# A change to a kernel

A Trainium2 kernel in Tile for eight cores. Each change is traced through the code before it is run; then its result is given, and at the end why.

## The inputs

From the reference program:

~~~python
kernel_name = 'mk_adaln_ffn_d2_seqx_r8_968af3'
~~~

The reference program's inputs, by name, type and shape, before any split over the cores:

~~~text
x: bfloat16 [32, 128, 128]
cond_512: bfloat16 [32, 64]
L0_cond_weight: bfloat16 [128, 128]
L0_cond_bias: bfloat16 [128]
L0_cond_affine_w: bfloat16 [128, 64]
L0_cond_affine_b: bfloat16 [128]
L0_ffn_Wg: bfloat16 [128, 8]
L0_ffn_W1: bfloat16 [8, 128, 176]
L0_ffn_W2: bfloat16 [8, 128, 176]
L0_ffn_W3: bfloat16 [8, 176, 128]
L0_ffn_Ws1: bfloat16 [128, 352]
L0_ffn_Ws2: bfloat16 [128, 352]
L0_ffn_Ws3: bfloat16 [352, 128]
L1_cond_down_project: bfloat16 [128, 32]
L1_cond_down_gamma: bfloat16 [64, 32]
L1_cond_down_beta: bfloat16 [64, 32]
L1_cond_up_project: bfloat16 [32, 128]
L1_cond_up_gamma: bfloat16 [64, 128]
L1_cond_up_beta: bfloat16 [64, 128]
L1_ffn_ln1_g: bfloat16 [128]
L1_ffn_ln1_b: bfloat16 [128]
L1_ffn_w_qkv: bfloat16 [128, 384]
L1_ffn_b_qkv: bfloat16 [384]
L1_ffn_w_o: bfloat16 [128, 128]
L1_ffn_b_o: bfloat16 [128]
L1_ffn_ln2_g: bfloat16 [128]
L1_ffn_ln2_b: bfloat16 [128]
L1_ffn_gate_w: bfloat16 [128, 8]
L1_ffn_gate_b: bfloat16 [8]
L1_ffn_W1: bfloat16 [8, 128, 512]
L1_ffn_b1: bfloat16 [8, 512]
L1_ffn_W2: bfloat16 [8, 512, 128]
L1_ffn_b2: bfloat16 [8, 128]
~~~

## The kernel

This version passes the check below.

~~~python
import functools
import numpy as np
import ml_dtypes
from contextlib import ExitStack
from concourse import bass, mybir
from concourse.libnrt import (TRN2_NUM_CORES_PER_NODE, PhysicalAddress, get_dma_mask_from_physical,
                              logical_to_physical_core_id)
F32 = mybir.dt.float32
BF16 = mybir.dt.bfloat16
ALU = mybir.AluOpType
ACT = mybir.ActivationFunctionType
AX = mybir.AxisListType
ALL = ("core_a", "core_b", "hbm")
def input_shard_spec():
    return {"x": (ALL, None, None), "cond_512": (ALL, None)}
def _const_table():
    p = np.arange(128)
    ident = np.eye(128, dtype=np.float32)
    fold = np.eye(128, dtype=np.float32)
    fold[127, :] = -1.0
    ejc = np.stack([np.where(p % 32 == 8 * j, -1.0, 0.0) for j in range(4)], axis=1)
    mask = np.stack([((p % 32) // 8 == j).astype(np.float32) for j in range(4)], axis=1)
    sel = np.zeros((128, 128), np.float32)
    for e in range(8):
        sel[e, 16 * e:16 * e + 16] = 1.0 / 16.0
    last = np.stack([(p != 127).astype(np.float32), (p == 127).astype(np.float32)], axis=1)
    return (ident.astype(ml_dtypes.bfloat16),
            np.concatenate([fold, ejc, mask, last, sel], axis=1).astype(ml_dtypes.bfloat16))
@functools.cache
def _phys(node_id_4):
    return [logical_to_physical_core_id(lg, node_id_4, trn_type="TRN2") for lg in range(TRN2_NUM_CORES_PER_NODE)]
def send_to_first(tc, cc, sem, every, mine):
    for arm in tc.SwitchCoreId([mybir.EngineType.Pool]):
        rank = arm.logical % 8
        phys = _phys(arm.node_id_4)
        first = (arm.logical - rank) % TRN2_NUM_CORES_PER_NODE
        dst = phys[first]
        pa = PhysicalAddress.from_phys(dst)
        cc.remote_dma(every[:, rank, :], mine, remote_sem=sem, pid=pa.pnc, routing_id=pa.rid,
                      dma_engine_mask=get_dma_mask_from_physical(phys[first + rank], dst))
        if rank == 0:
            total = sum(get_dma_mask_from_physical(phys[first + r], dst).bit_count() for r in range(8))
            cc.wait_inc(sem, total, acquire=[every])
def after(tc, inst, prev):
    tc.add_manual_dep(inst.ins, prev.ins.name,
                      mybir.DependencyInfo(mybir.DependencyClass.NoSync, mybir.DependencyReason.DATA),
                      reason="queue order")
def ahead(tc, g, n=150):
    with tc.high_priority(offset=n):
        next(g, None)
def drain(*gens):
    for g in gens:
        for _ in g:
            pass
def weave(a, b, na=1, nb=1):
    live = [a, b]
    while live:
        for g, n in ((a, na), (b, nb)):
            if g in live:
                for _ in range(n):
                    if next(g, StopIteration) is StopIteration:
                        live.remove(g)
                        break
def kernel(tc, ins, outs):
    nc = tc.nc
    V, S, G, T, Y = nc.vector, nc.scalar, nc.gpsimd, nc.tensor, nc.sync
    out = outs[0]
    itab, ctab = [nc.inline_tensor(a, name=n) for a, n in zip(_const_table(), ("itab", "ctab"))]
    with ExitStack() as es:
        P1 = es.enter_context(tc.tile_pool(name="persist", bufs=1))
        W = es.enter_context(tc.tile_pool(name="work", bufs=2))
        H3 = es.enter_context(tc.tile_pool(name="hid", bufs=6))
        PM = es.enter_context(tc.tile_pool(name="psm", bufs=6, space=bass.MemoryType.PSUM))
        PC = es.enter_context(tc.tile_pool(name="psacc", bufs=1, space=bass.MemoryType.PSUM))
        def pt(name, shape, dt=BF16):
            return P1.tile(shape, dt, name=name)
        def wt(name, shape, dt=BF16):
            return W.tile(shape, dt, name=name, tag=name)
        def psm(shape, dt=F32):
            return PM.tile(list(shape), dt, name="m", tag="m")
        def row(name):
            return ins[name].rearrange("(o c) -> o c", o=1)
        def col(name):
            return ins[name].rearrange("(c o) -> c o", o=1)
        accs = [PC.tile([128, 256], F32, name=f"acc{h}") for h in range(2)]
        identt = pt("identt", [128, 128])
        consts = pt("consts", [128, 266])
        cond = pt("cond", [4, 64])
        aw = pt("aw", [128, 64])
        wc = pt("wc", [128, 128])
        xtok = pt("xtok", [128, 4, 128])
        cA = pt("cA", [128, 2])
        cB = pt("cB", [128, 8])
        wg = pt("wg", [128, 8])
        ws1 = pt("ws1", [128, 384])
        ws2 = pt("ws2", [128, 384])
        ws3 = pt("ws3", [128, 3, 128])
        w1a = pt("w1a", [128, 8, 176])
        w2a = pt("w2a", [128, 8, 176])
        w3 = pt("w3", [128, 11, 128])
        dp = pt("dp", [128, 32])
        up = pt("up", [32, 128])
        everyA = pt("everyA", [128, 8, 256])
        everyB = [pt(f"everyB{s}", [128, 8, 128]) for s in range(2)]
        gb = pt("gb", [128, 320])
        wqkv = pt("wqkv", [128, 384])
        wo = pt("wo", [128, 128])
        bo_row = pt("bo_row", [1, 128])
        condT = pt("condT", [128, 4])
        wu = pt("wu", [128, 4, 128])
        bor = pt("bor", [128, 128])
        ones1 = pt("ones1", [128, 128])
        acts = [pt(f"act{h}", [128, 256]) for h in range(2)]
        gw = pt("gw", [128, 8])
        grow = pt("grow", [128, 8])
        m1 = pt("m1", [128, 8, 512])
        m2 = pt("m2", [128, 32, 128])
        b2 = pt("b2", [8, 128])
        Y.dma_start(out=cond[:], in_=ins["cond_512"][:, :])
        S.dma_start(out=aw[:], in_=ins["L0_cond_affine_w"][:, :])
        Y.dma_start(out=identt[:], in_=itab[:, :])
        S.dma_start(out=wc[:], in_=ins["L0_cond_weight"][:, :])
        G.dma_start(out=cA[:, 0:1], in_=col("L0_cond_affine_b"))
        G.dma_start(out=cA[:, 1:2], in_=col("L0_cond_bias"))
        xv = ins["x"].rearrange("s l c -> l s c")
        for h in range(2):
            Y.dma_start(out=xtok[:, 2 * h:2 * h + 2, :], in_=xv[:, 2 * h:2 * h + 2, :])
        Y.dma_start(out=ws1[:, 0:352], in_=ins["L0_ffn_Ws1"][:, :])
        Y.dma_start(out=ws2[:, 0:352], in_=ins["L0_ffn_Ws2"][:, :])
        for h in range(2):
            for w, n in ((w1a, "L0_ffn_W1"), (w2a, "L0_ffn_W2")):
                Y.dma_start(out=w[:, 4 * h:4 * h + 4, :], in_=ins[n][4 * h:4 * h + 4].rearrange("e c h -> c e h"))
        G.dma_start(out=wg[:], in_=ins["L0_ffn_Wg"][:, :])
        G.dma_start(out=gb[0:64, 0:32], in_=ins["L1_cond_down_gamma"][:, :])
        G.dma_start(out=gb[0:64, 32:64], in_=ins["L1_cond_down_beta"][:, :])
        G.dma_start(out=gb[0:64, 64:192], in_=ins["L1_cond_up_gamma"][:, :])
        for i, n in enumerate(["L1_ffn_ln1_g", "L1_ffn_ln1_b", "L1_ffn_ln2_g", "L1_ffn_ln2_b"]):
            Y.dma_start(out=cB[:, i:i + 1], in_=col(n))
        Y.dma_start(out=ws3[:, 0:2, :], in_=ins["L0_ffn_Ws3"][0:256, :].rearrange("(c p) k -> p c k", p=128))
        Y.dma_start(out=ws3[0:96, 2, :], in_=ins["L0_ffn_Ws3"][256:352, :])
        Y.dma_start(out=w3[:], in_=ins["L0_ffn_W3"].rearrange("e h k -> (e h) k").rearrange("(p c) k -> p c k", c=11))
        Y.dma_start(out=consts[:], in_=ctab[:, :])
        Y.dma_start(out=cB[:, 4:7], in_=ins["L1_ffn_b_qkv"].rearrange("(k c) -> c k", k=3))
        Y.dma_start(out=wqkv[:], in_=ins["L1_ffn_w_qkv"][:, :])
        Y.dma_start(out=wo[:], in_=ins["L1_ffn_w_o"][:, :])
        ident = identt[:]
        fold = consts[:, 0:128]
        ejc = consts[:, 128:132]
        sel8 = consts[0:8, 138:266]
        zeros = pt("zeros", [128, 128])
        V.memset(zeros[:], 0.0)
        warm = pt("warm", [128, 2], F32)
        S.activation(warm[:], zeros[:, 0:2], ACT.Silu)
        nhalf = pt("nhalf", [128, 4], F32)
        V.memset(nhalf[:], -0.5)
        V.memset(condT[64:128, :], 0.0)
        V.memset(ones1[:], 0.0)
        for r in (0, 32, 64):
            V.memset(ones1[r:r + 1, :], 1.0)
        V.memset(ws1[:, 352:384], 0.0)
        V.memset(ws2[:, 352:384], 0.0)
        V.memset(ws3[96:128, 2, :], 0.0)
        V.memset(gb[64:128, :], 0.0)
        V.memset(grow[:], 0.0)
        for t in (everyA, *everyB):
            V.memset(t[:], 0.0)
        with tc.high_priority(offset=-3000):
            for _ in range(36):
                T.matmul(accs[0][:, 0:128], zeros[:], zeros[:], start=True, stop=True)
        tr_ps = psm([128, 2, 128], BF16)
        T.transpose(tr_ps[0:64, 1, 0:4], cond[:], ident[0:4, 0:4])
        T.transpose(tr_ps[0:64, 0, :], aw[:], ident)
        wc_ps = psm([128, 128], BF16)
        T.transpose(wc_ps[:], wc[:], ident)
        awT = pt("awT", [64, 128])
        wT = pt("wT", [128, 128])
        wT2 = pt("wT2", [128, 128])
        V.tensor_copy(condT[0:64, :], tr_ps[0:64, 1, 0:4])
        V.tensor_copy(awT[:], tr_ps[0:64, 0, :])
        S.activation(wT2[:], wc_ps[:], ACT.Square)
        cAf = pt("cAf", [128, 2], F32)
        V.tensor_copy(cAf[:], cA[:])
        st_ps = psm([128, 8])
        T.matmul(st_ps[:, 0:4], awT[:], condT[0:64, :], start=True, stop=True)
        sT = pt("sT", [128, 4], F32)
        V.tensor_scalar(sT[:], st_ps[:, 0:4], 0.125, cAf[:, 0:1], ALU.mult, ALU.add)
        s2 = pt("s2", [128, 4])
        V.tensor_tensor(s2[:], sT[:], sT[:], ALU.mult)
        V.tensor_copy(wT[:], wc_ps[:])
        d_ps = psm([128, 8])
        T.matmul(d_ps[:, 0:4], wT2[:], s2[:], start=True, stop=True)
        dd = pt("dd", [128, 4], F32)
        V.tensor_scalar(dd[:], d_ps[:, 0:4], 1e-8, None, ALU.add)
        dco = pt("dco", [128, 4], F32)
        for h in range(2):
            dpow = G.tensor_tensor(dco[:, 2 * h:2 * h + 2], dd[:, 2 * h:2 * h + 2], nhalf[:, 0:2], ALU.pow)
        G.dma_start(out=gb[0:64, 192:320], in_=ins["L1_cond_up_beta"][:, :])
        G.dma_start(out=dp[:], in_=ins["L1_cond_down_project"][:, :])
        G.dma_start(out=up[:], in_=ins["L1_cond_up_project"][:, :])
        Y.dma_start(out=m1[:], in_=ins["L1_ffn_W1"].rearrange("e c h -> c e h"))
        Y.dma_start(out=b2[:], in_=ins["L1_ffn_b2"][:, :])
        Y.dma_start(out=bo_row[:], in_=row("L1_ffn_b_o"))
        Y.dma_start(out=gw[:], in_=ins["L1_ffn_gate_w"][:, :])
        Y.dma_start(out=grow[0:1, :], in_=row("L1_ffn_gate_b"))
        for h in range(2):
            Y.dma_start(out=m2[:, 16 * h:16 * h + 16, :],
                        in_=ins["L1_ffn_W2"][4 * h:4 * h + 4].rearrange("e f k -> (e f) k").rearrange("(c p) k -> p c k", p=128))
        weff = pt("weff", [128, 4, 128])
        for b in range(4):
            V.tensor_scalar(weff[:, b, :], wT[:], sT[:, b:b + 1], None, ALU.mult)
        xT = pt("xT", [128, 512])
        yf = pt("yf", [128, 512], F32)
        yT = pt("yT", [128, 512])
        for h in range(2):
            hs = slice(h * 256, h * 256 + 256)
            x_ps = psm([128, 256], BF16)
            for t in range(2):
                T.transpose(x_ps[:, t * 128:(t + 1) * 128], xtok[:, 2 * h + t, :], ident)
            S.copy(xT[:, hs], x_ps[:])
        for h in range(2):
            hs = slice(h * 256, h * 256 + 256)
            y_ps = psm([128, 256])
            for t in range(2):
                b = 2 * h + t
                sl = slice(b * 128, (b + 1) * 128)
                T.matmul(y_ps[:, t * 128:(t + 1) * 128], weff[:, b, :], xT[:, sl], start=True, stop=True)
            for t in range(2):
                b = 2 * h + t
                sl = slice(b * 128, (b + 1) * 128)
                if t == 0:
                    V.tensor_scalar(yf[:, sl], y_ps[:, 0:128], dco[:, b:b + 1], cAf[:, 1:2], ALU.mult, ALU.add)
                else:
                    yact = S.activation(yf[:, sl], y_ps[:, 128:256], ACT.Identity, bias=cAf[:, 1:2],
                                        scale=dco[:, b:b + 1])
            ylast = V.tensor_scalar(yT[:, hs], yf[:, hs], 256.0, -256.0, ALU.min, ALU.max)
        w1p = pt("w1p", [128, 11, 128])
        w2p = pt("w2p", [128, 11, 128])
        def permute(h):
            for eng, dst, src, prev in ((S.copy, w1p, w1a, yact), (V.tensor_copy, w2p, w2a, ylast)):
                inst = eng(dst[:, :, 64 * h:64 * h + 64],
                           src[:].rearrange("q e h -> q (e h)").rearrange("q (p c) -> q c p", c=11)[:, :, 64 * h:64 * h + 64])
                if h == 1 or dst is w2p:
                    after(tc, inst, prev)
        wd = pt("wd", [128, 4, 32])
        zb = pt("zb", [128, 128])
        m1p = pt("m1p", [128, 8, 512])
        cBf = pt("cBf", [128, 8], F32)
        maskf = pt("maskf", [128, 6], F32)
        foldg = pt("foldg", [128, 128])
        g1c, b1c, g2c, b2c, bqc, bkc, bvc = [cBf[:, i:i + 1] for i in range(7)]
        for t in (wu, *acts, bor):
            after(tc, G.memset(t[:], 0.0), dpow)
        vaugs, mexps, nts = [], [], []
        for h in range(2):
            va = pt(f"vaug{h}", [128, 2, 16, 9])
            after(tc, G.memset(va[:, :, :, 8:9], 1.0), dpow)
            me = pt(f"mexp{h}", [128, 2, 128])
            after(tc, G.memset(me[:], 0.0), dpow)
            n2 = pt(f"n2{h}", [128, 2, 128])
            vaugs.append(va)
            mexps.append(me)
            nts.append(n2)
        gwg = pt("gwg", [128, 8])
        def cond1():
            dn_ps = psm([128, 4, 64])
            for b in range(4):
                T.matmul(dn_ps[:, b, :], condT[:, b:b + 1].broadcast_to([128, 128]), gb[:, 0:64], start=True, stop=True)
            up_ps = [psm([32, 2, 256]) for _ in range(2)]
            for b in range(4):
                T.matmul(up_ps[b // 2][:, b % 2, :], condT[:, b:b + 1].broadcast_to([128, 32]), gb[:, 64:320],
                         start=True, stop=True)
            yield
            after(tc, G.tensor_copy(cBf[:, 0:7], cB[:, 0:7]), dpow)
            after(tc, G.tensor_copy(maskf[:], consts[:, 132:138]), dpow)
            dn = pt("dn", [128, 4, 64], F32)
            after(tc, S.copy(dn[:], dn_ps[:]), yact)
            us = pt("us", [32, 4, 256], F32)
            for q in range(2):
                after(tc, S.copy(us[:, 2 * q:2 * q + 2, :], up_ps[q][:]), yact)
            yield
            wdt = pt("wdt", [128, 4, 32], F32)
            after(tc, G.tensor_tensor(wdt[:], dn[:, :, 0:32], dp[:].unsqueeze(1).broadcast_to([128, 4, 32]), ALU.mult), pool_gate[0])
            G.tensor_tensor(wd[:], wdt[:], dn[:, :, 32:64], ALU.add)
            wut = pt("wut", [32, 4, 128], F32)
            for q in range(2):
                bs = slice(2 * q, 2 * q + 2)
                after(tc, G.tensor_tensor(wut[:, bs, :], us[:, bs, 0:128], up[:].unsqueeze(1).broadcast_to([32, 2, 128]), ALU.mult), pool_gate[0])
                G.tensor_tensor(wu[0:32, bs, :], wut[:, bs, :], us[:, bs, 128:256], ALU.add)
            yield
        def fold1():
            after(tc, G.tensor_scalar(foldg[:], fold, g2c, None, ALU.mult), dpow)
            G.tensor_copy(foldg[:, 127:128], cB[:, 3:4])
            for e2 in range(4):
                f_ps = [psm([128, 512]) for _ in range(2)]
                for i in range(2):
                    T.matmul(f_ps[i][:], foldg[:], m1[:, 2 * e2 + i, :], start=True, stop=True)
                for i in range(2):
                    S.copy(m1p[:, 2 * e2 + i, :], f_ps[i][:])
                yield
            G.dma_start(out=m1p[127:128, :, :].rearrange("o e f -> o (e f)"),
                        in_=ins["L1_ffn_b1"].rearrange("e f -> (e f)").rearrange("(o f) -> o f", o=1), accum_op=ALU.add)
            z_ps = psm([128, 128])
            T.matmul(z_ps[:], sel8, b2[:], start=True, stop=True)
            S.copy(zb[:], z_ps[:])
            yield
        def gates(src, wmat, brow, box):
            lg_ps = psm([128, 2, 8])
            for t in range(2):
                T.matmul(lg_ps[:, t, :], src[:, t * 128:(t + 1) * 128], wmat, start=True, stop=brow is None)
                if brow is not None:
                    T.matmul(lg_ps[:, t, :], ones1[:], brow, start=False, stop=True)
            lg = lg_ps
            mx = wt("mx", [128, 2, 8], F32)
            for t in range(2):
                V.max(mx[:, t, :], lg[:, t, :])
            df = wt("df", [128, 2], F32)
            V.tensor_tensor(df[:], mx[:, :, 0], mx[:, :, 1], ALU.subtract)
            th = wt("th", [128, 2], F32)
            S.activation(th[:], df[:], ACT.Tanh, scale=0.5)
            yield
            ga = wt("ga", [128, 2, 8], F32)
            gc = wt("gc", [128, 2, 8], F32)
            V.tensor_tensor(ga[:], lg[:], mx[:, :, 1:2].broadcast_to([128, 2, 8]), ALU.is_ge)
            V.tensor_tensor(gc[:], lg[:], mx[:, :, 0:1].broadcast_to([128, 2, 8]), ALU.is_ge)
            wl = wt("wl", [128, 2], F32)
            V.tensor_scalar(wl[:], th[:], -0.5, 0.5, ALU.mult, ALU.add)
            V.tensor_tensor(gc[:], gc[:], th[:].unsqueeze(2).broadcast_to([128, 2, 8]), ALU.mult)
            V.tensor_tensor(ga[:], ga[:], wl[:].unsqueeze(2).broadcast_to([128, 2, 8]), ALU.mult)
            ge = wt("ge", [128, 2, 128])
            gev = ge[:].rearrange("p t (e r) -> p t e r", r=16)
            g8 = None
            if brow is None:
                V.tensor_tensor(gev, ga[:].unsqueeze(3).broadcast_to([128, 2, 8, 16]),
                                gc[:].unsqueeze(3).broadcast_to([128, 2, 8, 16]), ALU.add)
            else:
                g8 = wt("g8", [128, 2, 8])
                V.tensor_tensor(g8[:], ga[:], gc[:], ALU.add)
                G.tensor_copy(gev, g8[:].unsqueeze(3).broadcast_to([128, 2, 8, 16]))
            yield
            g_ps = psm([128, 256], BF16)
            for t in range(2):
                T.transpose(g_ps[:, t * 128:(t + 1) * 128], ge[:, t, :], ident)
            gt = wt("G", [128, 256])
            S.copy(gt[:], g_ps[:])
            box.append((gt, g8))
            yield
        last_silu = [None]
        PAIRS = [(11, 12), (13, 0), (1, 2), (3, 4), (5, 6), (7, 8), (9, 10)]
        class Ffn0:
            def __init__(self, h, gbox):
                self.h, self.gbox, self.hd = h, gbox, {}
                self.ts = slice(h * 256, (h + 1) * 256)
            def wts(self, c):
                if c < 11:
                    return w1p[:, c, :], w2p[:, c, :], w3[:, c, :]
                q = c - 11
                return ws1[:, 128 * q:128 * q + 128], ws2[:, 128 * q:128 * q + 128], ws3[:, q, :]
            def up(self, k):
                y = yT[:, self.ts]
                pa = psm([128, 2, 256])
                pb = psm([128, 2, 256])
                for i, c in enumerate(PAIRS[k]):
                    T.matmul(pa[:, i, :], self.wts(c)[0], y, start=True, stop=True)
                for i, c in enumerate(PAIRS[k]):
                    T.matmul(pb[:, i, :], self.wts(c)[1], y, start=True, stop=True)
                sa = H3.tile([128, 2, 256], BF16, name="sa", tag="sa")
                hd = self.hd[k] = H3.tile([128, 2, 256], BF16, name="hd", tag="hd")
                last_silu[0] = S.activation(sa[:], pa[:], ACT.Silu)
                V.tensor_tensor(hd[:], sa[:], pb[:], ALU.mult)
            def gate(self, k, eng):
                i0 = 0 if PAIRS[k][0] < 11 else 1
                hd = self.hd[k]
                return eng.tensor_tensor(hd[:, i0:2, :], hd[:, i0:2, :],
                                  self.gbox[0][0][:].unsqueeze(1).broadcast_to([128, 2 - i0, 256]), ALU.mult)
            def down(self, k):
                acc = accs[self.h][:]
                for i, c in enumerate(PAIRS[k]):
                    if c == 11:
                        T.matmul(acc, ident, xT[:, self.ts], start=True, stop=False, skip_group_check=True)
                    T.matmul(acc, self.wts(c)[2], self.hd[k][:, i, :], start=False, stop=(c == 10), skip_group_check=True)
            def out(self):
                x1 = wt("x1", [128, 256])
                S.copy(x1[:], accs[self.h][:])
                return x1
        def stats(src, nm):
            st = wt(nm + "st", [128, 2, 6], F32)
            mv = wt(nm + "mv", [128, 2, 2], F32)
            for t in range(2):
                V.bn_stats(st[:, t, :], src[:, t, :])
            for t in range(2):
                V.bn_aggr(mv[:, t, :], st[:, t, :])
            ve = wt(nm + "ve", [128, 2], F32)
            V.tensor_scalar(ve[:], mv[:, :, 1], 1e-5, None, ALU.add)
            rs = wt(nm + "rs", [128, 2], F32)
            G.tensor_tensor(rs[:], ve[:], nhalf[:, 0:2], ALU.pow)
            return mv, rs
        SC = float(1.0 / np.sqrt(8.0))
        class Attn:
            def __init__(self, h, x1):
                self.h, self.x1 = h, x1
                self.va, self.me = vaugs[h], mexps[h]
                self.x3 = accs[h][:].rearrange("p (t c) -> p t c", t=2)
                self.PT, self.mt = {}, {}
            def pre(self):
                h, x1, va = self.h, self.x1, self.va
                dn = psm([32, 256])
                for t in range(2):
                    T.matmul(dn[:, t * 128:(t + 1) * 128], wd[:, 2 * h + t, :], x1[:, t * 128:(t + 1) * 128], start=True, stop=True)
                yield
                act = self.act = acts[h]
                S.activation(act[0:32, :], dn[:], ACT.Relu)
                x2p = psm([128, 2, 128])
                for t in range(2):
                    T.matmul(x2p[:, t, :], x1[:, t * 128:(t + 1) * 128], ident, start=(t == 0), stop=False, skip_group_check=True)
                for t in range(2):
                    T.matmul(x2p[:, t, :], act[:, t * 128:(t + 1) * 128], wu[:, 2 * h + t, :], start=False, stop=True,
                             skip_group_check=True)
                yield
                mv, rs = stats(x2p, "l1")
                yield
                x2 = x2p
                n = wt("n1", [128, 2, 128])
                for t in range(2):
                    V.tensor_scalar(n[:, t, :], x2[:, t, :], mv[:, t, 0:1], rs[:, t:t + 1], ALU.subtract, ALU.mult)
                yield
                n_ps = psm([128, 256], BF16)
                for t in range(2):
                    T.transpose(n_ps[:, t * 128:(t + 1) * 128], n[:, t, :], ident)
                hT = wt("hT", [128, 256])
                S.activation(hT[:], n_ps[:], ACT.Identity, bias=b1c, scale=g1c)
                yield
                qp = psm([128, 256])
                T.matmul(qp[:], wqkv[:, 0:128], hT[:], start=True, stop=True)
                kp = psm([128, 256])
                T.matmul(kp[:], wqkv[:, 128:256], hT[:], start=True, stop=True)
                vp = psm([128, 2, 128])
                for t in range(2):
                    T.matmul(vp[:, t, :], hT[:, t * 128:(t + 1) * 128], wqkv[:, 256:384], start=True, stop=True)
                qb = wt("qb", [128, 2, 128])
                S.activation(qb[:].rearrange("p s q -> p (s q)"), qp[:], ACT.Identity, bias=bqc)
                kb = self.kb = wt("kb", [128, 2, 128])
                S.activation(kb[:].rearrange("p s q -> p (s q)"), kp[:], ACT.Identity, bias=bkc)
                S.copy(va[:, :, :, 0:8], vp[:].rearrange("p s (h d) -> p s h d", d=8))
                qm = self.qm = wt("qm", [128, 2, 4, 128])
                for j in range(4):
                    V.tensor_scalar(qm[:, :, j, :], qb[:], maskf[:, j:j + 1], None, ALU.mult)
                yield
            def score(self, s, gp):
                gg = (2 * gp, 2 * gp + 1)
                sb = {g: psm([128, 4, 128]) for g in gg}
                for j in range(4):
                    for g in gg:
                        r = slice(32 * g, 32 * g + 32)
                        T.matmul(sb[g][:, j, :], self.qm[r, s, j, :], self.kb[r, s, :], start=True, stop=True)
                for g in gg:
                    V.reduce_max(self.me[:, s, :].rearrange("p (h d) -> p h d", d=8)[:, 4 * g:4 * g + 4, 0],
                                 sb[g][:], axis=AX.X)
            def maxT(self, s):
                mt_ps = psm([128, 128], BF16)
                T.transpose(mt_ps[:], self.me[:, s, :], ident)
                self.mt[s] = wt("mt", [128, 128])
                S.copy(self.mt[s][:], mt_ps[:])
                self.PT[s] = wt("PT", [128, 4, 4, 128])
            def expT(self, s, gg=(0, 1, 2, 3)):
                kb, qm, mt = self.kb, self.qm, self.mt[s]
                rr = {g: slice(32 * g, 32 * g + 32) for g in gg}
                sp = {g: psm([128, 4, 128]) for g in gg}
                for g in gg:
                    T.matmul(sp[g][:].rearrange("p j q -> p (j q)"), kb[rr[g], s, :],
                             qm[rr[g], s, :, :].rearrange("p j q -> p (j q)"), start=True, stop=False,
                             skip_group_check=True)
                for j in range(4):
                    for g in gg:
                        T.matmul(sp[g][:, j, :], ejc[rr[g], j:j + 1].broadcast_to([32, 128]), mt[rr[g], :],
                                 start=False, stop=(j == 3), skip_group_check=True)
                for g in gg:
                    e = S.activation(self.PT[s][:, g, :, :], sp[g][:], ACT.Exp, scale=SC)
                    if self.h == 0 and s == 0:
                        after(tc, e, last_silu[0])
            def value(self, s):
                PT, va = self.PT[s], self.va
                op = psm([128, 16, 9])
                for hh in range(16):
                    T.matmul(op[:, hh, :], PT[:, hh // 4, hh % 4, :], va[:, s, hh, :], start=True, stop=True)
                rc = wt("rc", [128, 16], F32)
                V.reciprocal(rc[:], op[:, :, 8])
                ob = wt("ob", [128, 16, 8])
                V.tensor_tensor(ob[:], op[:, :, 0:8], rc[:].unsqueeze(2).broadcast_to([128, 16, 8]), ALU.mult)
                yield
                ot_ps = psm([128, 128], BF16)
                T.transpose(ot_ps[:], ob[:].rearrange("p h d -> p (h d)"), ident)
                oT = wt("oT", [128, 128])
                S.copy(oT[:], ot_ps[:])
                T.matmul(self.x3[:, s, :], oT[:], wo[:], start=False, stop=(s == 1), skip_group_check=True)
                yield
            def bias(self):
                bo_ps = psm([1, 128])
                T.matmul(bo_ps[:], cB[:, 6:7], wo[:], start=True, stop=True)
                V.tensor_tensor(bor[0:1, :], bo_ps[:], bo_row[:], ALU.add)
                G.tensor_scalar(gwg[:], gw[:], g2c, None, ALU.mult)
                bg_ps = psm([128, 8])
                T.matmul(bg_ps[:], cB[:, 3:4].broadcast_to([128, 128]), gw[:], start=True, stop=True)
                hi = pt("hi", [128, 8])
                V.tensor_copy(grow[32:33, :], bg_ps[32:33, :])
                V.tensor_copy(hi[64:65, :], bg_ps[64:65, :])
                V.tensor_tensor(grow[64:65, :], bg_ps[64:65, :], hi[64:65, :], ALU.subtract)
            def resid(self):
                h, x1, x3 = self.h, self.x1, self.x3
                for t in range(2):
                    sl = slice(t * 128, (t + 1) * 128)
                    T.matmul(x3[:, t, :], x1[:, sl], ident, start=(t == 0), stop=False, skip_group_check=True)
                    T.matmul(x3[:, t, :], self.act[:, sl], wu[:, 2 * h + t, :], start=False, stop=False, skip_group_check=True)
                    T.matmul(x3[:, t, :], ones1[:], bor[:], start=False, stop=False, skip_group_check=True)
            def post(self):
                x3 = self.x3
                mv, rs = stats(x3, "l2")
                yield
                n2 = nts[self.h]
                for t in range(2):
                    V.tensor_scalar(n2[:, t, :], x3[:, t, :], mv[:, t, 0:1], rs[:, t:t + 1], ALU.subtract, ALU.mult)
                yield
                n_ps = psm([128, 256], BF16)
                for t in range(2):
                    T.transpose(n_ps[:, t * 128:(t + 1) * 128], n2[:, t, :], ident)
                nF = wt("nF", [128, 256])
                S.copy(nF[:], n_ps[:])
                self.nT = wt("nT", [128, 256])
                S.activation(self.nT[:], n_ps[:], ACT.Identity, bias=maskf[:, 5:6], scale=maskf[:, 4:5])
                gbox = []
                yield from gates(nF, gwg[:], grow[:], gbox)
                self.g1, g8 = gbox[0]
                self.xe = wt("xe", [128, 8, 256])
                for e2 in range(4):
                    gps = psm([128, 2, 256])
                    for i in range(2):
                        for t in range(2):
                            T.matmul(gps[:, i, t * 128:(t + 1) * 128],
                                     g8[:, t, 2 * e2 + i:2 * e2 + i + 1].broadcast_to([128, 128]), ident,
                                     start=True, stop=True)
                    V.tensor_tensor(self.xe[:, 2 * e2:2 * e2 + 2, :], self.nT[:].unsqueeze(1).broadcast_to([128, 2, 256]),
                                    gps[:], ALU.mult)
                    if e2 % 2:
                        yield
        def moe(h, at, mines):
            x1, g1, acc = at.x1, at.g1, at.x3
            for t in range(2):
                T.matmul(acc[:, t, :], x1[:, t * 128:(t + 1) * 128], ident, start=False, stop=False, skip_group_check=True)
            late = []
            def down(c0, hd):
                for t in range(2):
                    for i in range(2):
                        T.matmul(acc[:, t, :], hd[:, i, t * 128:(t + 1) * 128], m2[:, c0 + i, :], start=False,
                                 stop=(c0 + i == 31), skip_group_check=True)
            for e in range(8):
                xe = at.xe[:, e, :]
                for q in range(2):
                    k = 2 * e + q
                    u = psm([128, 2, 256])
                    for i in range(2):
                        c = 2 * q + i
                        T.matmul(u[:, i, :], m1p[:, e, 128 * c:128 * c + 128], xe, start=True, stop=True)
                    hd = H3.tile([128, 2, 256], BF16, name="mh", tag="mh")
                    if k % 8 in (2, 5, 7):
                        V.tensor_scalar(hd[:], u[:], 0.0, None, ALU.max)
                    else:
                        S.activation(hd[:], u[:], ACT.Relu)
                    if len(late) >= 2:
                        down(*late.pop(0))
                    late.append((4 * e + 2 * q, hd))
                yield
            for t in range(2):
                T.matmul(acc[:, t, :], g1[:, t * 128:(t + 1) * 128], zb[:], start=False, stop=False, skip_group_check=True)
            for one in late:
                down(*one)
            for t in range(2):
                if t == 0:
                    S.copy(mines[:, t, :], acc[:, t, :])
                else:
                    V.tensor_copy(mines[:, t, :], acc[:, t, :])
            yield
        def hot(g):
            ahead(tc, g)
        mineA = pt("mineA", [128, 2, 128])
        mineB = pt("mineB", [128, 2, 128])
        ov = out.rearrange("(r q s) l c -> q s l r c", r=8, q=2)
        with tc.collective(replica_groups=[list(range(8))], shared_outs=[e[:] for e in (everyA, *everyB)], sems=3) as cc:
            g0a, g0b, pool_gate = [], [], []
            fa, fb = Ffn0(0, g0a), Ffn0(1, g0b)
            ga, gb_ = gates(yT[:, 0:256], wg[:], None, g0a), gates(yT[:, 256:512], wg[:], None, g0b)
            permute(0)
            c1 = cond1()
            next(c1)
            fa.up(0)
            permute(1)
            next(ga)
            fa.up(1)
            next(c1)
            fa.up(2)
            hot(ga)
            fa.up(3)
            next(ga)
            fa.down(0)
            fa.gate(1, V)
            fa.gate(2, G)
            fa.up(4)
            pool_gate.append(fa.gate(3, G))
            fa.down(1)
            next(gb_)
            fa.up(5)
            fa.gate(4, V)
            next(gb_)
            fa.up(6)
            fa.gate(5, V)
            fb.up(0)
            fa.down(2)
            fa.down(4)
            fa.gate(6, V)
            next(gb_)
            fb.up(1)
            fa.down(5)
            fa.down(3)
            drain(c1)
            fb.up(2)
            fa.down(6)
            A = Attn(0, fa.out())
            ap = A.pre()
            fb.gate(1, V)
            fb.down(0)
            fb.up(3)
            hot(ap)
            fb.gate(2, G)
            fb.down(1)
            fb.up(4)
            hot(ap)
            fb.gate(3, G)
            hot(ap)
            fb.down(2)
            fb.up(5)
            fb.gate(4, V)
            hot(ap)
            f1 = fold1()
            next(f1)
            fb.up(6)
            after(tc, S.activation(warm[:], zeros[:, 0:2], ACT.Exp), last_silu[0])
            next(f1)
            fb.down(3)
            fb.gate(5, V)
            hot(ap)
            fb.down(4)
            fb.gate(6, V)
            hot(ap)
            fb.down(5)
            fb.down(6)
            with tc.high_priority(offset=60):
                B = Attn(1, fb.out())
            bp = B.pre()
            A.score(0, 0)
            A.score(0, 1)
            next(f1)
            next(f1)
            A.bias()
            hot(bp)
            hot(bp)
            A.score(1, 0)
            next(bp)
            A.maxT(0)
            A.expT(0, (0, 1))
            next(bp)
            next(bp)
            A.expT(0, (2, 3))
            A.resid()
            A.score(1, 1)
            next(bp)
            A.maxT(1)
            v = A.value(0)
            next(v)
            A.expT(1)
            drain(v)
            B.score(0, 0)
            B.score(0, 1)
            v = A.value(1)
            next(v)
            drain(v)
            B.score(1, 0)
            B.maxT(0)
            ap = A.post()
            next(ap)
            B.expT(0)
            B.score(1, 1)
            next(ap)
            next(ap)
            B.resid()
            B.maxT(1)
            next(ap)
            v = B.value(0)
            next(v)
            B.expT(1)
            drain(v)
            next(ap)
            drain(ap)
            drain(f1)
            ma = moe(0, A, mineA)
            v = B.value(1)
            next(ma)
            next(v)
            next(ma)
            drain(v)
            weave(B.post(), ma)
            send_to_first(tc, cc, cc.sems[0], everyA[:], mineA[:].rearrange("p s c -> p (s c)"))
            ev = everyA[:].rearrange("p r (s c) -> p r s c", s=2)
            for s in range(2):
                Y.dma_start(out=ov[0, s], in_=ev[:, :, s, :])
            drain(moe(1, B, mineB))
            for s in range(2):
                send_to_first(tc, cc, cc.sems[1 + s], everyB[s][:], mineB[:, s, :])
            for s in range(2):
                (Y if s == 0 else S).dma_start(out=ov[1, s], in_=everyB[s][:])
~~~

## The check

Each version is built for the chip and then run in the instruction-level simulator with its race detector on. The run must end, and the outputs must be finite and agree with the reference within bounds. A version can fail by a data race, a semaphore race, a deadlock, NaN or inf, wrong values, a read of memory that it has not written, or a refusal by the build. The simulator fills memory that was never written with NaN and refuses most reads of bytes that still belong to an earlier tile. Tile gives a tile its slot at its first write; tiles of one tag take their slots in the order in which the code first writes them, while other ready work may be reordered; a deadlock over slots is found when the kernel is built.

## Change 1, to the kernel above

~~~diff
--- before.py
+++ after.py
@@ -422,8 +422,8 @@
                 n = wt("n1", [128, 2, 128])
                 for t in range(2):
                     V.tensor_scalar(n[:, t, :], x2[:, t, :], mv[:, t, 0:1], rs[:, t:t + 1], ALU.subtract, ALU.mult)
-                yield
                 n_ps = psm([128, 256], BF16)
+                yield
                 for t in range(2):
                     T.transpose(n_ps[:, t * 128:(t + 1) * 128], n[:, t, :], ident)
                 hT = wt("hT", [128, 256])
@@ -453,8 +453,9 @@
                         r = slice(32 * g, 32 * g + 32)
                         T.matmul(sb[g][:, j, :], self.qm[r, s, j, :], self.kb[r, s, :], start=True, stop=True)
                 for g in gg:
-                    V.reduce_max(self.me[:, s, :].rearrange("p (h d) -> p h d", d=8)[:, 4 * g:4 * g + 4, 0],
-                                 sb[g][:], axis=AX.X)
+                    i = V.reduce_max(self.me[:, s, :].rearrange("p (h d) -> p h d", d=8)[:, 4 * g:4 * g + 4, 0],
+                                     sb[g][:], axis=AX.X)
+                return i
             def maxT(self, s):
                 mt_ps = psm([128, 128], BF16)
                 T.transpose(mt_ps[:], self.me[:, s, :], ident)
@@ -511,21 +512,24 @@
                     T.matmul(x3[:, t, :], x1[:, sl], ident, start=(t == 0), stop=False, skip_group_check=True)
                     T.matmul(x3[:, t, :], self.act[:, sl], wu[:, 2 * h + t, :], start=False, stop=False, skip_group_check=True)
                     T.matmul(x3[:, t, :], ones1[:], bor[:], start=False, stop=False, skip_group_check=True)
-            def post(self):
+            def post(self, behind=None):
                 x3 = self.x3
                 mv, rs = stats(x3, "l2")
                 yield
                 n2 = nts[self.h]
                 for t in range(2):
-                    V.tensor_scalar(n2[:, t, :], x3[:, t, :], mv[:, t, 0:1], rs[:, t:t + 1], ALU.subtract, ALU.mult)
-                yield
+                    i = V.tensor_scalar(n2[:, t, :], x3[:, t, :], mv[:, t, 0:1], rs[:, t:t + 1], ALU.subtract, ALU.mult)
+                    if behind is not None:
+                        after(tc, i, behind[0])
                 n_ps = psm([128, 256], BF16)
+                yield
                 for t in range(2):
                     T.transpose(n_ps[:, t * 128:(t + 1) * 128], n2[:, t, :], ident)
                 nF = wt("nF", [128, 256])
                 S.copy(nF[:], n_ps[:])
                 self.nT = wt("nT", [128, 256])
                 S.activation(self.nT[:], n_ps[:], ACT.Identity, bias=maskf[:, 5:6], scale=maskf[:, 4:5])
+                yield
                 gbox = []
                 yield from gates(nF, gwg[:], grow[:], gbox)
                 self.g1, g8 = gbox[0]
@@ -666,10 +670,10 @@
             A.maxT(0)
             A.expT(0, (0, 1))
             next(bp)
-            next(bp)
             A.expT(0, (2, 3))
+            A.score(1, 1)
             A.resid()
-            A.score(1, 1)
+            next(bp)
             next(bp)
             A.maxT(1)
             v = A.value(0)
@@ -680,32 +684,49 @@
             B.score(0, 1)
             v = A.value(1)
             next(v)
+            B.score(1, 0)
             drain(v)
-            B.score(1, 0)
             B.maxT(0)
-            ap = A.post()
+            behind = []
+            ap = A.post(behind)
             next(ap)
             B.expT(0)
-            B.score(1, 1)
-            next(ap)
+            behind.append(B.score(1, 1))
             next(ap)
             B.resid()
             B.maxT(1)
             next(ap)
+            next(ap)
             v = B.value(0)
             next(v)
             B.expT(1)
+            next(ap)
             drain(v)
             next(ap)
-            drain(ap)
+            v = B.value(1)
+            hot(v)
+            next(ap)
             drain(f1)
             ma = moe(0, A, mineA)
-            v = B.value(1)
             next(ma)
-            next(v)
+            hot(v)
+            drain(ap)
             next(ma)
-            drain(v)
-            weave(B.post(), ma)
+            bp = B.post()
+            next(bp)
+            next(ma)
+            next(ma)
+            next(bp)
+            next(ma)
+            next(bp)
+            next(ma)
+            next(bp)
+            next(ma)
+            next(bp)
+            next(bp)
+            next(ma)
+            drain(bp)
+            drain(ma)
             send_to_first(tc, cc, cc.sems[0], everyA[:], mineA[:].rearrange("p s c -> p (s c)"))
             ev = everyA[:].rearrange("p r (s c) -> p r s c", s=2)
             for s in range(2):
~~~

### Trace

1. The hunks, in order.
 - `Attn.pre`: `n_ps = psm(...)` moves above its `yield`. Tag `m` (six banks).
 - `score` keeps the result of `V.reduce_max` and returns the last one.
 - `post(self, behind=None)`: the two `n2` instructions may get an `after` edge to `behind[0]`. The yield moves below the `psm` call, and one extra yield follows `nT`.
 - Schedule around `A.expT(0, (2, 3))`: `A.score(1, 1)` now comes before `A.resid()`, and one `next(bp)` moves down.
 - Schedule tail: `B.score(1, 0)` comes before `drain(v)`, the nexts of `ap` are spread out, `B.value(1)` runs through `hot`, and `weave` is replaced by a written-out interleaving.

2. Does moving `n_ps = psm([128, 256], BF16)` before `yield` change its slot? A tile gets its slot at its first write, and that is `T.transpose(n_ps[...` after the yield. The call alone reserves nothing, so the hunk does nothing in `pre` except keep the tile symbolic for longer. The same holds in `post`.

3. Is `pre` of B stepped fully? Its yields are: dn, x2p, stats, n1, hT, qm, six in all. The steps are two `hot(bp)`, `next(bp)` after `A.score(1, 0)`, one after `A.expT(0, (0, 1))`, and two after `A.resid()`. That makes six. `B.score(0, 0)` reads `self.qm` and `self.kb`, which the sixth step sets, and it comes later. No attribute is missing.

4. Slots of tag `m` around that place. `x2p` of B is written in the second `hot(bp)` and last read by `n1` in step 4. Between them come `A.score(1, 0)` (2 tiles), `maxT(0)` (1) and `expT(0, (0, 1))` (2): five tiles plus `x2p` is six banks. The next tiles belong to `expT(0, (2, 3))`, and they wait for some earlier release. `n1` needs only `x2p`, `mv` and `rs`, none of which needs a later tile, so it releases. After that, `A.score(1, 1)`, `n_ps`, `qp`, `kp` and `vp` depend only on earlier tiles and are read close by. No cycle forms.

5. `A.maxT(1)` transposes `self.me[:, 1, :]`, which needs `A.score(1, 0)` and `A.score(1, 1)`; both are issued before it. `A.resid()` starts the accumulation in `accs[0]` with `start=(t == 0)` and comes before `A.value(0)` and `A.value(1)`, which add with `start=False`. `bor` was written by `A.bias()`, earlier. The start matmul therefore still precedes every addition in code order.

6. Does `behind` hold an entry when it is read? `ap = A.post(behind)` runs nothing. The first `next(ap)` stops after `stats`. Then `behind.append(B.score(1, 1))` runs. The second `next(ap)` reaches `after(tc, i, behind[0])`, so index 0 exists. For B, `behind` is None and the edge is skipped.

7. Can that edge close a cycle? `n2` of A must follow the `reduce_max` of `B.score(1, 1)`, both on VectorE. That reduce needs the score matmuls, whose operands are B's `qm` and `kb` and whose banks come from earlier tiles. The four tiles of `B.expT(0)` are released by Exp on `mt` of B, which is earlier too. None of them waits for A's `n2`, and `n2` reads `accs[0]`, not a tag `m` bank. The edge points backward in code order, and since nothing that the reduce needs waits for A's `n2`, it only delays. `reduce_max` must return an object with `.ins`, as `V.tensor_scalar` does for `ylast`; its builder is not printed.

8. Steps of `A.post`. Yields: stats 1, n2 2, nT 3, gates 4, 5, 6, xe 0–3 7, xe 4–7 8. Nexts: 1 after `A.post`; 2 after the append; 3 and 4 after `B.maxT(1)`; 5 after `B.expT(1)`; 6 after `drain(v)`; 7 after `hot(v)`. `drain(ap)` does the rest. None raises StopIteration.

9. Does `moe(0, A, mineA)` read things before they exist? Its first `next(ma)` evaluates `at.g1`, set at the head of step 7, and reads `at.xe[:, 0, :]`, written in step 7 by `e2 == 0`. Expert 1 is issued after `drain(ap)`; a middle expert, 4, reads xe written by step 8; expert 7 is the last. `m1p` and `zb` are finished by `drain(f1)` before the first `next(ma)`, the accumulating DMA into partition 127 included. All reads follow their writes.

10. `lg_ps` now lives from step 4 to step 5. Between them are `op` of `B.value(0)` and four `sp` tiles of `B.expT(1)`: with `lg_ps`, six banks. `ot_ps` in `drain(v)` is the seventh. The last readers of `lg_ps` are `is_ge` instructions that need `mx` from the same tile and nothing later, so the bank frees itself. For B, `lg_ps` is held only over expert 6, two `u` tiles.

11. `B.value(1)` has two yields. The first `hot(v)` does `op`, `rc`, `ob`; the second does the transpose, `oT` and the matmul into `x3[:, 1, :]`. Nothing stands after its last yield, so the missing `drain(v)` loses no instruction. `self.PT[1]` was written by `B.expT(1)` before. Could the raised priority put the `x3` matmul ahead of `B.resid()`? It writes the bytes that `resid` wrote for t = 1, and Tile tracks that write-after-write; the clearing start at t = 0 was issued before that one. `B.post()` reads `x3` in `stats` only afterwards.

12. Two-slot tags. `mt` and `PT` go A0, A1, B0, B1. B's `PT[0]` needs A's released by `A.value(0)`, and B's `PT[1]` needs `A.value(1)`; both are earlier. `rc`, `ob` and `oT` rotate with readers in the same or the next step, and `B.score(1, 0)` placed inside `A.value(1)` uses none of them. `G` goes fa, fb, A, B; fa's and fb's readers are long past. `xe`, `nT` and `x1` have one tile per half.

13. Tail counts. `ma`: two nexts, then 3 and 4, 5, 6, 7, 8, then `drain(ma)` for the late downs and the copies into `mineA`. `B.post`: nexts 1 to 6, then `drain(bp)` gives xe 0–7 before `moe(1, B, mineB)`. `send_to_first` for `mineA` comes after `drain(ma)`. `moe(0)` adds to `accs[0]` after A's `n2` read it, a write-after-read that Tile tracks.

14. PSUM conflicts: six `m` banks plus two accumulators are eight, unchanged. The Trainium skill warns of colliding accesses to one bank and quadrant; each live tile owns a bank, and Tile orders engine pairs on it. Collectives and semaphores are untouched.

15. Weighing: every generator count agrees, every moved read follows its write, and no tile waits for a later one. The riskiest new access is expert 0 of `moe(0)` reading `xe` with only half of it written; the seventh `next(ap)` before `next(ma)` closes it. The residue is the unseen return value of `reduce_max` and scheduler behaviour under the new edge. The forecast is a pass.

Verdict before the run: it passes the check (chance of passing: 90 in 100).

### Result

The version passed the check.

## Why change 1 passed

A near version read memory that it had not written, or went out of bounds:

~~~text
concourse.bass_interp.WorkerFailure: Worker process crashed during simulation: 1 (exit code 1), 2 (exit code 1), 3 (exit code 1), 4 (exit code 1), 5 (exit code 1), 6 (exit code 1), 7 (exit code 1), 8 (exit code 1)
Worker 1 raised RuntimeError: Attempt to read data for sbuf tensor xe_1101 (id: 176) accessed memory that's uninitialized
(The other workers' errors are in this exception's `raised`, and on stderr.)
~~~

From that version to this one:

~~~diff
--- before.py
+++ after.py
@@ -711,4 +711,5 @@
             next(ma)
             hot(v)
+            drain(ap)
             next(ma)
             bp = B.post()
~~~

The break that the near version shows is half of `xe` never being written. In `post`, the loop `for e2 in range(4):` writes two experts a trip and yields after the second and the fourth, so `ap` has eight yields in all: stats, `n2`, `nT`, three in `gates`, then experts 0 to 3, then 4 to 7.

The schedule gives seven `next(ap)`. The seventh sets `self.g1` and writes experts 0 to 3. Only `drain(ap)`, between `hot(v)` and the second `next(ma)`, resumes the generator to write experts 4 to 7. Code after the last resumed yield emits nothing at all, so no scheduling can supply it.

The near version lacks exactly that line. Its experts 0 to 3 are sound; from expert 4, `xe = at.xe[:, e, :]` feeds a matmul with bytes that no instruction writes. Its message, `sbuf tensor xe_1101` "accessed memory that's uninitialized", fits; expert 4 as the first reader follows from the code order, since the message names neither the expert nor the instruction.

The rule is generator behaviour in the code; the message confirms it. With the line, all eight experts exist before expert 1 is issued.

On a chip. No chip run of this version is shown, and a pass in the simulator leaves that open.

The trace in hindsight. Steps 8 and 9 decide it: step 8 counts eight yields and seven nexts with "`drain(ap)` does the rest", and step 9 has expert 4 read what that eighth resume writes. Recounted, both hold. Step 15 ranks the neighbouring risk first, expert 0 with the seventh `next(ap)`; the near run shows the line that matters for the other half is `drain(ap)`.

Steps 7 and 15 left open what `reduce_max` returns, since its builder is not printed; the passing run settles that the edge builds. It also settles the slot doubts of steps 4, 10 and 12 for the build: no deadlock was found.

To carry over. When a change adds a yield to a generator or replaces a drain with single nexts, count yields against resumes and check that whatever a later reader indexes, here `xe` for experts 4 to 7, is emitted by a resume that precedes it.
